# A change to a kernel

A Trainium2 kernel in raw Bass. Each change is traced through the code before it is run; then its result is given, and at the end why.

## The inputs

From the reference program:

~~~python
kernel_name = 'mk_gps_d1_gnn_r16_367c94'
~~~

The reference program's inputs, by name, type and shape:

~~~text
x: float32 [6250, 256]
src: int32 [100000]
dst: int32 [100000]
edge_weight: float32 [100000]
L0_gnn_W: float32 [256, 256]
L0_gnn_b: float32 [256]
L0_gnn_gamma: float32 [256]
L0_gnn_beta: float32 [256]
L0_mix_Wq: float32 [256, 256]
L0_mix_Wkv: float32 [512, 256]
L0_mix_Wproj: float32 [256, 256]
L0_mix_bproj: float32 [256]
L0_ffn_gate_w: float32 [256, 16]
L0_ffn_gate_b: float32 [16]
L0_ffn_w1: float32 [16, 256, 512]
L0_ffn_b1: float32 [16, 512]
L0_ffn_w2: float32 [16, 512, 256]
L0_ffn_b2: float32 [16, 256]
L0_ffn_gamma: float32 [256]
L0_ffn_beta: float32 [256]
~~~

## The kernel

This version passes the check below. Parts that the changes do not touch are left out, as marked.

~~~python
import math
from contextlib import ExitStack
import numpy as np
import concourse.bass as bass
from concourse import mybir
N = 6250
E = 100000
D = 256
P = 128
NT = 49
NP = NT * P
LASTN = N - 48 * P
G = 98
GE = 1024
PAD = G * GE - E
M = 80
RT = 8
RC = RT * P
EXP = 16
CAP = 6528
DROWS = EXP * CAP + P
AROWS = NP + P
ROW = 258
NI = 113
RS = 5
def spread(edges):
    p = min(max(edges / E, 0.0), 1.0)
    return 7.0 * math.sqrt(E * p * (1 - p)) / (E / N)
def plan():
    last = []
    for t in range(NT):
        hi = min(P * (t + 1), N)
        g = 0
        while g < G - 1:
# ... lines 35 to 37 left out
            g += 1
        last.append(g)
    lo, hi, need = [], [], []
    for g in range(G):
        lo.append(P * sum(1 for t in range(NT) if last[t] < g))
        start = GE * g - PAD
        top = start / E * N + spread(start) + M + 8
        tl = min(NT - 1, max(int(math.ceil(top / P)) - 1, 0))
        need.append(tl)
        hi.append(min(P * (tl + 1), NP) - M)
    for g in range(G):
        hi[g] = max(hi[g], lo[g])
    return last, lo, hi, need
LAST, LO, HI, NEED = plan()
class Sem:
    def __init__(self, handle):
        self.handle = handle
        self.count = 0
def build(nc, A, out):
    f32 = mybir.dt.float32
    f16 = mybir.dt.float16
    bf16 = mybir.dt.bfloat16
    i32 = mybir.dt.int32
    u32 = mybir.dt.uint32
    ALU = mybir.AluOpType
    ACT = mybir.ActivationFunctionType
    AX = mybir.AxisListType
    SP, POOL, SC, V, PE = nc.sync, nc.gpsimd, nc.scalar, nc.vector, nc.tensor
    ctx = ExitStack()
    def sb(name, shape, dt):
        return ctx.enter_context(nc.sbuf_tensor(name, shape, dt))
    def dram(name, shape, dt):
        return nc.dram_tensor(name, shape, dt, kind="Internal").ap()
    queue = {"sp": [], "pool": [], "act": [], "dve": [], "pe": []}
    sems = {}
    def sem(name):
        if name not in sems:
            sems[name] = Sem(ctx.enter_context(nc.semaphore("k_" + name)))
        return sems[name]
    def emit(eng, method, args, kw, w, s, by):
        tok = None
        if s is not None:
            q = sem(s)
            q.count += by
            tok = (q, q.count)
            s = q
        queue[eng].append((method, args, kw, [x for x in w if x is not None], s, by))
        return tok
    def dve(method, *args, w=(), s=None, **kw):
        return emit("dve", method, args, kw, w, s, 1)
    def act(method, *args, w=(), s=None, **kw):
        return emit("act", method, args, kw, w, s, 1)
    def pe(method, *args, w=(), s=None, **kw):
        return emit("pe", method, args, kw, w, s, 1)
    def pool(method, *args, w=(), s=None, **kw):
        return emit("pool", method, args, kw, w, s, 1)
    def dma(eng, o, i, w=(), s=None):
        m = {"sp": SP, "act": SC, "pool": POOL}[eng].dma_start
        return emit(eng, m, (o, i), {}, w, s, 16)
    def call(eng, fn, w=(), s=None, by=1):
        return emit(eng, fn, (), {}, w, s, by)
    big = sb("big", [P, 32768], f32)
    big16 = big[:, :].bitcast(f16)
    RA, RB, RCC = 0, NT * 256, 2 * NT * 256
    xa = big[:, RA:RA + NT * 256].rearrange("p (t c) -> p t c", c=256)
    xb = big[:, RB:RB + NT * 256].rearrange("p (t c) -> p t c", c=256)
    yhl = big16[:, 2 * RB:2 * RB + NT * 512].rearrange("p (t c) -> p t c", c=512)
    degrow = big[0:2, RCC:RCC + NP + M]
    wslot = big16.rearrange("p (e c) -> p e c", c=4096)
    rawslot = big[:, :].rearrange("p (e c) -> p e c", c=2048)
    acc = sb("acc", [P, 2, RC + M], f32)
    src = sb("src", [P, G * 8], i32)
    loc = sb("loc", [P, G * 8], f16)
    w12 = sb("w12", [P, 2, G * 8], f16)
    ring = sb("ring", [P, RS, 4, 512], f16)
    oh = sb("oh", [P, 2, 3, 2, M, 4], f16)
    offs = sb("offs", [1, 2, 100], i32)
    flag = sb("flag", [1, 4], i32)
    ident = sb("ident", [P, P], f32)
    ident16 = sb("ident16", [P, P], f16)
    halfi = sb("halfi", [P, P], f32)
    tri = sb("tri", [P, P], f16)
    ones16 = sb("ones16", [P, P], f16)
    iota = sb("iota", [P, M, 4], f16)
    wq = sb("wq", [P, 2, 256], f32)
    wg = sb("wg", [P, 2, 256], f32)
    gw = sb("gw", [P, 2, EXP], f32)
    mm_ = sb("mm", [P, 2, 256], f32)
    ks = sb("ks", [P, 2, P], f32)
    rows3 = sb("rows3", [P, 2, 256], f32)
    bank = sb("bank", [48, 1296], bf16)
    sel = sb("sel", [48, EXP], bf16)
    sel32 = sb("sel32", [48, EXP + 3], f32)
    iota16 = sb("iota16", [P, EXP], u32)
    tokid = sb("tokid", [P, NT], i32)
    tailt = sb("tailt", [P, EXP], f32)
    head = sb("head", [1, EXP], f32)
    stat = sb("stat", [P, 6, NT], f32)
    tinyv = sb("tinyv", [P, 2], f32)
    join = sb("join", [1, 4], f32)
    pscr = sb("pscr", [1, 1], f32)
    seen_tail = sb("seen_tail", [1, EXP], f32)
    misc = sb("misc", [P, 5504], f32)
    misc16 = misc[:, :].bitcast(f16)
    miscf = [0]
    def cut(n):
        a = miscf[0]
        miscf[0] += n
        return misc[:, a:a + n]
    xbuf = [cut(256) for _ in range(2)]
    xtb = [cut(256) for _ in range(2)]
    eb, rb, qb = cut(256), cut(256), cut(256)
    hb, ub, zb = cut(256), cut(256), cut(256)
    t1b, ztb = eb, ub
    rowb = [cut(260) for _ in range(2)]
    small = [cut(96) for _ in range(1)][0]
    itemb = miscf[0]
    itrow = [cut(260) for _ in range(3)]
    izt = [cut(256).bitcast(f16) for _ in range(1)]
    ih = [cut(512).bitcast(f16) for _ in range(1)]
    iy = [cut(256) for _ in range(2)]
    assert miscf[0] - itemb >= 2048 and miscf[0] <= 5504, (miscf[0], itemb)
    isml = sb("isml", [1, 4, 64], f32)
    imax = sb("imax", [1, 4, 8], u32)
    ioff = sb("ioff", [1, 4, 4], i32)
    gmax = sb("gmax", [P, 8], f32)
    gidx = sb("gidx", [P, 8], u32)
    gm = sb("gm", [P, 2, EXP], f16)
    slot = sb("slot", [P, 2], i32)
    pb = [ctx.enter_context(nc.psum_tensor(f"pb{i}", [P, 512], f32)) for i in range(8)]
    ytab = dram("ytab", [NP, 512], f16)
    xtd = dram("xtd", [P, NT * 256], f32)
    accd0 = dram("accd0", [P, NT * 256], f32)
    disp = dram("disp", [DROWS, ROW], f32)
    accd = dram("accd", [AROWS, 256], f32)
    zd = dram("zd", [NP, 256], f32)
    x3 = A["x_pt"].rearrange("p (t c) -> p t c", c=256)
    ringf = ring[:, :, :, :].rearrange("p a b c -> p (a b c)").bitcast(f32)
    dsti = ringf[:, 0:784].bitcast(i32)
    wf = ringf[:, 784:1568]
    tmp = ringf[:, 1568:2352]
    tmp2 = ringf[:, 2352:3136]
    basei = ringf[:, 3136:3234].bitcast(i32)
    lohi = ringf[:, 3234:3430]
    good = ringf[:, 3430:3528]
    cnts = ringf[:, 3528:3626]
    basef = ringf[:, 3626:3724]
    dstf = misc[:, 0:784]
    sw16 = misc16[:, 2 * 784:4 * 784].rearrange("p (a c) -> p a c", a=2)
    t_dst = dma("sp", dsti, A["dstT"], s="ld_dst")
    t_w = dma("act", wf, A["wT"], s="ld_w")
    dma("sp", basei, A["gbase"], s="ld_base")
    t_base = dma("sp", lohi, A["lohi"], s="ld_base")
    t_iota = dma("act", iota[:, :, :], A["iota"], s="ld_iota")
    dma("act", ones16[:, :], A["ones16"], s="ld_iota")
    t_iota = dma("act", ident[:, :], A["ident"], s="ld_iota")
    xtok = []
    for i in range(7):
        xtok.append(dma("sp", xa[:, 7 * i:7 * i + 7, :], x3[:, 7 * i:7 * i + 7, :], s=f"ld_x{i}"))
    t_src = dma("act", src[:, :], A["srcT"], s="ld_src")
    wkv = misc[:, 1568:2592].rearrange("p (h c) -> p h c", h=2)
    wpj = misc[:, 2592:3104].rearrange("p (h c) -> p h c", h=2)
    vb = [misc[:, 3104 + 264 * i:3104 + 264 * i + 264].rearrange("p (h c) -> p h c", h=2) for i in range(2)]
    kb = [misc[:, 3632 + 256 * i:3632 + 256 * i + 256] for i in range(2)]
    ke = [misc[:, 4144 + 256 * i:4144 + 256 * i + 256] for i in range(2)]
    kr = [misc[:, 4656 + 256 * i:4656 + 256 * i + 256] for i in range(2)]
    bmask = misc[:, 5168:5296]
    ctm = misc[:, 5296:5424]
    t_wkv = dma("act", wkv, A["WkvT"], s="ld_wkv")
    for o, n in ((wpj, "WprojT"), (bmask, "bmask"), (wq[:, :, :], "WqT"), (wg[:, :, :], "Wg"),
                 (gw[:, :, :], "gw"), (ident16[:, :], "ident16"), (halfi[:, :], "halfi"), (tri[:, :], "tri"),
                 (rows3[:, :, :], "rows3"), (sel32[:, :], "sel"), (iota16[:, :], "iota16"), (tokid[:, :], "tokid"),
                 (tailt[:, :], "tail0"), (head[:, :], "tail0r"), (tinyv[:, :], "lastv")):
        t_cst = dma("act", o, A[n], s="ld_cst")
    braw = acc[0:48, :, :].rearrange("p a b -> p (a b)")[:, 0:1296]
    bmk = isml[:, :, :]
    t_bank = dma("act", braw, A["biasraw"], s="ld_bank")
    i_ps = pool(POOL.memset, pscr[:, :], 0.0, s="pscr")
    call("act", lambda e: e.preload_act_table_set("natural_log_exp_and_others"))
    i_v = dve(V.memset, vb[0][:, :, 128:130], 1.0, s="vone")
    i_v = dve(V.memset, vb[1][:, :, 128:130], 1.0, s="vone")
    i_deg = dve(V.memset, degrow, 0.0, s="deg0")
    g8 = lambda a: a.rearrange("p (g k) -> p g k", k=8)
    bc8 = lambda a: a.unsqueeze(2).to_broadcast([P, G, 8])
    a0 = dve(V.tensor_copy, basef, basei, w=[t_base], s="ed")
    a1 = dve(V.tensor_copy, dstf, dsti, w=[t_dst], s="ed")
    a2 = dve(V.tensor_tensor, cnts, basef, lohi[:, 0:G], ALU.max, w=[a0], s="ed")
# ... lines 225 to 244 left out
    def window_regs(e, which, g, regs):
        if g % 4 == 0:
            n = min(4, G - g)
            e.reg_load(regs[:n], offs[0:1, which, g:g + n])
    regs = {}
    def get_regs(which):
        if which not in regs:
            regs[which] = [V.alloc_register(name=f"win{which}_{i}") for i in range(4)]
        return regs[which]
    def bounds(which, g):
        if which == 0:
            return LO[g], HI[g]
        return 0, RC - 1
    def window_add(which, g):
        def run(e):
            r = get_regs(which)
            window_regs(e, which, g, r)
            lo, hi = bounds(which, g)
            at = e.snap(r[g % 4], min_val=lo, max_val=hi)
            if which == 0:
                d = degrow[:, bass.ds(at, M)]
                return e.tensor_tensor(out=d, in0=d, in1=pb[g % 2][0:2, 0:M], op=ALU.add)
            d = acc[:, :, bass.ds(at, M)]
            s_ = pb[g % 2][:, 0:2 * M].rearrange("p (h m) -> p h m", h=2)
            return e.tensor_tensor(out=d, in0=d, in1=s_, op=ALU.add)
        return run
    def onehot(g, weighted, free):
        b = g % 2
        lg = loc[:, 8 * g:8 * g + 8].rearrange("p (j k) -> p j k", j=2).unsqueeze(2).to_broadcast([P, 2, M, 4])
        io = iota[:, :, :].unsqueeze(1).to_broadcast([P, 2, M, 4])
        return dve(V.tensor_tensor, oh[:, b, 0], io, lg, ALU.is_equal, w=[free], s="oh0")
    def onehot_w(g, part, eq, free):
        b = g % 2
        wp = w12[:, part, 8 * g:8 * g + 8].rearrange("p (j k) -> p j k", j=2).unsqueeze(2).to_broadcast([P, 2, M, 4])
        return dve(V.tensor_tensor, oh[:, b, 1 + part], oh[:, b, 0], wp, ALU.mult, w=[eq, free], s=f"oh{1 + part}")
    T = {}
    def seq(*gens):
        for g in gens:
            yield from g
    def par(lots):
        live = [[g, n] for g, n in lots]
        while live:
            for it in list(live):
                for _ in range(it[1]):
                    try:
                        next(it[0])
                    except StopIteration:
                        live.remove(it)
                        break
            yield
    def drive(g):
        for _ in g:
            pass
    def deg_groups():
        eqs, mms, adds = {}, {}, {}
        for g in range(G + 1):
            if g < G:
                eqs[g] = onehot(g, False, mms.get(g - 2)) if g else dve(
                    V.tensor_tensor, oh[:, 0, 0], iota[:, :, :].unsqueeze(1).to_broadcast([P, 2, M, 4]),
                    loc[:, 0:8].rearrange("p (j k) -> p j k", j=2).unsqueeze(2).to_broadcast([P, 2, M, 4]),
                    ALU.is_equal, w=[a8, t_iota], s="oh0")
                for j in range(2):
                    for k in range(4):
                        c = 8 * g + 4 * j + k
                        mms[g] = pe(PE.matmul, pb[g % 2][0:2, 0:M], w12[:, :, c], oh[:, g % 2, 0, j, :, k],
                                    start=(j + k == 0), stop=(j * 4 + k == 7),
                                    w=[eqs[g], adds.get(g - 2), a17] if j + k == 0 else [],
                                    s="degmm" if j * 4 + k == 7 else None)
            yield
            if g:
                adds[g - 1] = call("dve", window_add(0, g - 1), w=[mms[g - 1], adds.get(g - 2), i_deg, a7], s="degadd")
            yield
        T["degadd"] = adds[G - 1]
# ... lines 318 to 320 left out
    def newton(v, y, a, b, w, s):
        n0 = dve(V.tensor_tensor, a, y, y, ALU.mult, w=w, s=s)
        n1 = dve(V.tensor_tensor, a, a, v, ALU.mult, w=[n0], s=s)
        n2 = dve(V.tensor_scalar, a, a, -0.5, 1.5, ALU.mult, ALU.add, w=[n1], s=s)
        return dve(V.tensor_tensor, b, y, a, ALU.mult, w=[n2], s=s)
    xn_tok = {}
    def ln_x():
        fr = None
        for i in range(7):
            r = slice(7 * i, 7 * i + 7)
            for j in range(7):
                b0 = dve(V.bn_stats, bns[:, j, :], xa[:, 7 * i + j, :], w=[xtok[i], fr], s="lx")
                yield
                b1 = dve(V.bn_aggr, mv[:, j, :], bns[:, j, :], w=[b0], s="lx")
            c_ = dve(V.tensor_copy, mean[:, r], mv[:, :, 0], w=[b1], s="lx")
            b2 = dve(V.tensor_scalar, vv[:, r], mv[:, :, 1], 1e-5, None, ALU.add, w=[b1], s="lx")
            b3 = act(SC.activation, tA[:, r], vv[:, r], ACT.Ln, w=[b2], s="lxa")
            b4 = act(SC.activation, tB[:, r], tA[:, r], ACT.Exp, scale=-0.5, w=[b3], s="lxa")
            yield
            n0 = dve(V.tensor_tensor, tA[:, r], tB[:, r], tB[:, r], ALU.mult, w=[b4], s="lx")
            yield
            n1 = dve(V.tensor_tensor, tA[:, r], tA[:, r], vv[:, r], ALU.mult, w=[n0], s="lx")
            yield
            n2 = dve(V.tensor_scalar, tA[:, r], tA[:, r], -0.5, 1.5, ALU.mult, ALU.add, w=[n1], s="lx")
            yield
            n3 = dve(V.tensor_tensor, rstd[:, r], tB[:, r], tA[:, r], ALU.mult, w=[n2], s="lx")
            yield
            n4 = dve(V.scalar_tensor_tensor, nm[:, r], mean[:, r], -1.0, rstd[:, r], ALU.mult, ALU.mult, w=[n3, c_], s="lx")
            fr = b1
            for j in range(7):
                t = 7 * i + j
                xn_tok[t] = act(SC.activation, xa[:, t, :], xa[:, t, :], ACT.Identity, bias=nm[:, t:t + 1],
                                scale=rstd[:, t:t + 1], w=[n4, b1], s="xn")
                yield
    xt_tok, xst = {}, {}
    def attn_sums():
        kfree, ctxm = {}, {}
        for t in range(NT):
            while t not in xn_tok:
                yield
            n = LASTN if t == NT - 1 else P
            for h in range(2):
                tp = pe(PE.transpose, pb[2][:, h * 128:h * 128 + 128], xa[:, t, h * 128:h * 128 + 128], ident[:, :],
                        w=[xn_tok[t], xt_tok.get(t - 1), t_iota], s="atp")
            xt_tok[t] = act(SC.activation, xb[:, t, :], pb[2][:, 0:256], ACT.Copy, w=[tp], s="axt")
            T["xn_tp", t] = tp
            yield
            kv = pb[3 + t % 2]
            for h in range(2):
                m_ = pe(PE.matmul, kv[:, :], xb[:, t, h * 128:h * 128 + 128], wkv[:, h, :], start=(h == 0), stop=(h == 1),
                        w=[xt_tok[t], t_wkv, kfree.get(t - 2)], s="akv")
            b = t % 2
            e0 = act(SC.activation, ke[b], kv[:, 0:256], ACT.Exp, w=[m_, T.get(("k2", t - 2))], s="ake")
            r0 = act(SC.activation, kr[b], kv[:, 0:256], ACT.Relu, w=[m_], s="ake")
            v0 = act(SC.activation, vb[b][:, :, 0:128], kv[:, 256:512].rearrange("p (h c) -> p h c", h=2), ACT.Copy,
                     w=[m_, ctxm.get(t - 2)], s="ake")
            kfree[t] = v0
            yield
            k2 = dve(V.scalar_tensor_tensor, kb[b], ke[b], 1.0, kr[b], ALU.min, ALU.add, w=[r0, ctxm.get(t - 2), p0], s="ak2")
            T["k2", t] = k2
            for h in range(2):
                ctxm[t] = pe(PE.matmul, pb[5 + h][:, 0:130], kb[b][0:n, h * 128:h * 128 + 128], vb[b][0:n, h, 0:130],
                             start=(t == 0), stop=(t == NT - 1), w=[k2, v0, i_v], s="actx")
            if t % 7 == 6:
                i = t // 7
                xst[i] = dma("sp", xtd[:, 7 * i * 256:(7 * i + 7) * 256], big[:, RB + 7 * i * 256:RB + (7 * i + 7) * 256],
                             w=[xt_tok[t]], s=f"st_xt{i}")
            yield
        T["ctx"] = ctxm[NT - 1]
    def attn_mats():
        kfr = None
        for h in range(2):
            m0 = dve(V.tensor_tensor, ctm, pb[5 + h][:, 0:128], bmask, ALU.mult, w=[T["ctx"], t_cst, kfr], s="am")
            m1 = dve(V.tensor_scalar, ks[:, h, :], bmask, pb[5 + h][:, 128:129], None, ALU.mult, w=[T["ctx"]], s="am")
            yield
            m2 = pe(PE.transpose, pb[2][:, 0:128], ctm, ident[:, :], w=[m0, xt_tok[NT - 1], T.get("mevac")], s="amp")
            yield
            m3 = dve(V.tensor_copy, kb[0][:, 0:128], pb[2][:, 0:128], w=[m2, T["ctx"], T.get("mmm")], s="am")
            T["mt"] = m3
            yield
            m4 = pe(PE.matmul, pb[2][:, 256:512], kb[0][:, 0:128], wpj[:, h, :], start=True, stop=True,
                    w=[m3, T.get("mevac")], s="amp")
            T["mmm"] = m4
            yield
            kfr = m5 = dve(V.tensor_copy, mm_[:, h, :], pb[2][:, 256:512], w=[m4], s="am")
            T["mevac"] = m5
        T["attn"] = m5
    def bias_bank():
        scl = ((0, 512, 16.0), (512, 768, 256.0), (1024, 1280, 0.5))
        tk = None
        for a, b, f in scl:
            tk = dve(V.tensor_scalar, braw[:, a:b], braw[:, a:b], f, None, ALU.mult, w=[t_bank], s="bb")
        msk = sel32[:, EXP:EXP + 3]
        dve(V.tensor_copy, sel[:, :], sel32[:, 0:EXP], w=[t_cst], s="bb")
        tm = dve(V.tensor_scalar, rows3[:, 1, :], rows3[:, 1, :], 0.5, None, ALU.mult, w=[t_cst], s="bb")
        q1 = hb[0:48, :]
        for a in range(0, 1296, 216):
            r = slice(a, a + 216)
            p1 = eb[0:48, 0:108].bitcast(bf16)
            p2 = eb[0:48, 108:216].bitcast(bf16)
            p3 = ub[0:48, 0:108].bitcast(bf16)
            rr = q1[:, 0:216]
            k0 = dve(V.tensor_copy, p1, braw[:, r], w=[tk], s="bb")
            yield
            k1 = dve(V.tensor_tensor, rr, braw[:, r], p1, ALU.subtract, w=[k0], s="bb")
            yield
            k2 = dve(V.tensor_copy, p2, rr, w=[k1], s="bb")
            yield
            k3 = dve(V.tensor_tensor, p3, rr, p2, ALU.subtract, w=[k2], s="bb")
            yield
            k4 = dve(V.tensor_scalar, rr, p1, msk[:, 0:1], None, ALU.mult, w=[tm, k3], s="bb")
            yield
            k5 = dve(V.scalar_tensor_tensor, rr, p2, msk[:, 1:2], rr, ALU.mult, ALU.add, w=[k4], s="bb")
            yield
            tk = dve(V.scalar_tensor_tensor, bank[:, r], p3, msk[:, 2:3], rr, ALU.mult, ALU.add, w=[k5], s="bb")
            yield
        T["bank"] = tk
    drive(par([(deg_groups(), 2), (ln_x(), 2), (attn_sums(), 1)]))
    F = {}
    for n in ("gena", "genb", "genc", "gend", "gene"):
        for ph in (0, 1):
            sem(n + str(ph))
    NB = 13
    s_iota = misc16[:, 2 * 3104:2 * 3104 + 512]
    s_oh = [misc16[:, 2 * 3104 + 512 * (1 + i):2 * 3104 + 512 * (2 + i)] for i in range(2)]
    s_off = misc[:, 3872:3885]
    s_dl = misc[:, 3888:3901]
    s_w = misc16[:, 2 * 3904:2 * 3904 + 2]
    s_wf = misc[:, 3908:3910]
    s_idx = misc[:, 3912:3913].bitcast(i32)
    s_g = misc16[:, 2 * 3920:2 * 3920 + 512]
    def cw(b):
        return min(512, NP - 512 * b)
    def slow(ph, ready):
        sa, sbb, sc_, sd_, se_ = (sems[n + str(ph)].handle for n in ("gena", "genb", "genc", "gend", "gene"))
        def on_sp(e):
            f = e.value_load(flag[0:1, 0:1], min_val=0, max_val=1)
            with e.If(f):
                e.dma_start(s_iota, A["iota512"]).then_inc(sa, 16)
                e.dma_start(s_off, A["off13"]).then_inc(sa, 16)
                e.wait_ge(sa, 32)
        def on_dve(e):
            f = e.value_load(flag[0:1, 0:1], min_val=0, max_val=1)
            with e.If(f):
                e.wait_ge(sa, 32)
                with e.Fori(0, G * 8) as i:
                    e.wait_ge(sc_, i * NB + 1)
                    e.tensor_scalar(s_dl, s_off, dstf[:, bass.ds(i, 1)], None, ALU.add).then_inc(sbb, 1)
                    e.tensor_copy(s_w, sw16[:, :, bass.ds(i, 1)].rearrange("p a b -> p (a b)")).then_inc(sbb, 1)
                    if ph:
                        e.tensor_copy(s_wf, sw16[:, :, bass.ds(i, 1)].rearrange("p a b -> p (a b)")).then_inc(sbb, 1)
                        e.tensor_copy(s_idx, src[:, bass.ds(i, 1)]).then_inc(sbb, 1)
                    nb_ = 4 if ph else 2
                    per = nb_ + NB * (3 if ph else 2)
                    e.wait_ge(sbb, i * per + nb_)
                    for b in range(NB):
                        c = cw(b)
                        if ph:
                            for j in range(2):
                                e.tensor_scalar(s_oh[j][:, 0:c], s_iota[:, 0:c], s_dl[:, b:b + 1], s_wf[:, j:j + 1],
                                                ALU.is_equal, ALU.mult).then_inc(sd_, 1)
                            e.wait_ge(sc_, i * NB + b + 2)
                            for h in range(2):
                                o_ = xa[:, 4 * b:4 * b + c // P, h * 128:h * 128 + 128]
                                e.tensor_tensor(out=o_, in0=o_,
                                                in1=pb[2 + h][:, 0:c].rearrange("p (t c) -> p t c", c=128),
                                                op=ALU.add).then_inc(sbb, 1)
                            e.tensor_copy(join[0:1, 1:2], flag[0:1, 0:1]).then_inc(sbb, 1)
                            e.wait_ge(sbb, i * per + nb_ + 3 * (b + 1))
                        else:
                            e.tensor_scalar(s_oh[0][:, 0:c], s_iota[:, 0:c], s_dl[:, b:b + 1], None,
                                            ALU.is_equal).then_inc(sd_, 1)
                            e.wait_ge(sc_, i * NB + b + 2)
                            o_ = degrow[:, 512 * b:512 * b + c]
                            e.tensor_tensor(out=o_, in0=o_, in1=pb[7][0:2, 0:c], op=ALU.add).then_inc(sbb, 1)
                            e.tensor_copy(join[0:1, 1:2], flag[0:1, 0:1]).then_inc(sbb, 1)
                            e.wait_ge(sbb, i * per + nb_ + 2 * (b + 1))
        def on_pe(e):
            f = e.value_load(flag[0:1, 0:1], min_val=0, max_val=1)
            with e.If(f):
                e.sem_inc(sc_, 1)
                with e.Fori(0, G * 8) as i:
                    nb_ = 4 if ph else 2
                    per = nb_ + NB * (3 if ph else 2)
                    if ph:
                        e.wait_ge(se_, i * 16 + 16)
                    for b in range(NB):
                        c = cw(b)
                        e.wait_ge(sbb, i * per + nb_ + (3 if ph else 2) * b)
                        if ph:
                            e.wait_ge(sd_, (i * NB + b + 1) * 2)
                            for h in range(2):
                                for q, (yp, wp) in enumerate(((0, 0), (1, 0), (0, 1))):
                                    m_ = e.matmul(pb[2 + h][:, 0:c], s_g[:, yp * 256 + h * 128:yp * 256 + h * 128 + 128],
                                                  s_oh[wp][:, 0:c], start=(q == 0), stop=(q == 2))
                            m_.then_inc(sc_, 1)
                        else:
                            e.wait_ge(sd_, i * NB + b + 1)
                            e.matmul(pb[7][0:2, 0:c], s_w, s_oh[0][:, 0:c], start=True, stop=True).then_inc(sc_, 1)
        def on_pool(e):
            f = e.value_load(flag[0:1, 0:1], min_val=0, max_val=1)
            with e.If(f):
                with e.Fori(0, G * 8) as i:
                    per = 4 + NB * 3
                    e.wait_ge(sc_, i * NB + 1)
                    e.wait_ge(sbb, i * per + 4)
                    e.tensor_tensor(out=pscr[:, :], in0=pscr[:, :], in1=pscr[:, :], op=ALU.add)
                    e.indirect_dma_start(s_g, None, ytab, bass.IndirectOffsetOnAxis(ap=s_idx, axis=0)).then_inc(se_, 16)
                    e.wait_ge(se_, i * 16 + 16)
        call("sp", on_sp, w=ready)
        call("dve", on_dve, w=ready)
        ready = ready + [i_ps]
        call("pe", on_pe, w=ready)
        if ph:
            call("pool", on_pool, w=ready)
        return dve(V.tensor_copy, join[0:1, 2:3], flag[0:1, 0:1], s="join")
    drive(attn_mats())
    j0 = slow(0, [T["degadd"], a15, T["attn"], t_ed])
    ones2 = sb("ones2", [2, 1], f32)
    o2 = dve(V.memset, ones2[:, :], 1.0, s="ones2")
    for t in range(NT):
        dm = pe(PE.matmul, pb[7][:, t:t + 1], degrow[:, t * P:t * P + P], ones2[:, :], start=True, stop=True,
                w=[j0, o2], s="dgt")
    dg = sb("dg", [P, 4, NT], f32)
    deg, dinv, dup, ddn = (dg[:, i, :] for i in range(4))
    d0 = dve(V.tensor_scalar, deg, pb[7][:, 0:NT], 1.0, None, ALU.add, w=[dm], s="dgv")
    d1 = act(SC.activation, dup, deg, ACT.Ln, w=[d0], s="dga")
    d2 = act(SC.activation, ddn, dup, ACT.Exp, scale=-0.5, w=[d1], s="dga")
    d3 = newton(deg, ddn, dup, dinv, [d2], "dgv")
    d4 = dve(V.tensor_scalar, dup, dinv, 64.0, None, ALU.mult, w=[d3], s="dgv")
    t_dn = dve(V.tensor_scalar, ddn, dinv, 1.0 / 64, None, ALU.mult, w=[d3], s="dgv")
    ytoks, yst = {}, []
    for t in range(NT):
        ya = act(SC.activation, yhl[:, t, 0:256], xa[:, t, :], ACT.Copy, scale=dup[:, t:t + 1],
                 w=[d4, xst[t // 7], xn_tok[t]], s="yhi")
        ytoks[t] = dve(V.scalar_tensor_tensor, yhl[:, t, 256:512], xa[:, t, :], dup[:, t:t + 1], yhl[:, t, 0:256],
                       ALU.mult, ALU.subtract, w=[ya, d4], s="ylo")
        if t % 7 == 6:
            i = t // 7
            yst.append(dma("sp", ytab.rearrange("(t p) c -> p t c", p=P)[:, 7 * i:7 * i + 7, :], yhl[:, 7 * i:7 * i + 7, :],
                           w=[ytoks[t]], s=f"st_y{i}"))
    gat, gfree = {}, {}
    def gather(c):
        q = c // 4
        r = q % RS
        gat[q] = emit("pool", POOL.indirect_dma_start,
                      (ring[:, r, c % 4, :], None, ytab, bass.IndirectOffsetOnAxis(ap=src[:, c:c + 1], axis=0)), {},
                      yst + [t_src, t_ed, gfree.get(q - RS)], f"ga{r}", 16)
    FIRST = RS * 4
    for c in range(2, FIRST):
        gather(c)
    ytp, yev = {}, {}
    for t in range(NT):
        b = 2 + t % 2
        for h in range(2):
            for part in range(2):
                ytp[t] = pe(PE.matmul, pb[b][:, h * 128:h * 128 + 128],
                            yhl[:, t, part * 256 + h * 128:part * 256 + h * 128 + 128], ident16[:, :],
                            start=(part == 0), stop=(part == 1),
                            w=[ytoks[t], t_cst, yev.get(t - 2), T["attn"]], s="ytp")
        if t % 2:
            yev[t] = act(SC.activation, xa[:, t, :], pb[b][:, 0:256], ACT.Copy, w=[ytp[t], ytoks[t], T["xn_tp", t]], s="yeva")
        else:
            yev[t] = dve(V.tensor_copy, xa[:, t, :], pb[b][:, 0:256], w=[ytp[t], ytoks[t], T["xn_tp", t]], s="yevd")
    j1 = slow(1, [yev[NT - 1], yev[NT - 2], t_src] + yst)
    ast = []
    for i in range(7):
        ast.append(dma("sp", accd0[:, 7 * i * 256:(7 * i + 7) * 256], big[:, 7 * i * 256:(7 * i + 7) * 256],
                       w=[j1, yev[NT - 1], yev[NT - 2]], s=f"st_a{i}"))
    drive(bias_bank())
    m_ext = dve(V.memset, acc[:, :, :], 0.0, w=[T["bank"]], s="ext")
    slab = {}
    def load_slab(t):
        r = t % RT
        slab[t] = dma("sp", acc[:, :, r * P:r * P + P], accd0[:, t * 256:t * 256 + 256].rearrange("p (h c) -> p h c", h=2),
                      w=[ast[t // 7], T.get(("gnn", t - RT)), m_ext], s=f"slab{r}")
    for t in range(4):
        load_slab(t)
    nslab = [4]
    eqt, w1t, w2t, agg, addt = {}, {}, {}, {}, {}
    addt[-1] = m_ext
    def edge_steps(g):
        for r in range(16):
            if r == 0 and g == 0:
                prep(0, 0), prep(0, 1), prep(0, 2)
            if g + 1 < G and r in (3, 7, 11):
                prep(g + 1, (3, 7, 11).index(r))
            if r % 2 == 0:
                c = 8 * g + r // 2
                if c + FIRST - 0 < G * 8 and c >= 0:
                    T["next_gather"] = c
                products(g, r // 2)
                q = (8 * g + r // 2) // 4
                if (8 * g + r // 2) % 4 == 3:
                    for k in range(4):
                        cc = 4 * (q + RS) + k
                        if cc < G * 8:
                            pend.append(cc)
            if pend and r % 2 == 1:
                gather(pend.pop(0))
            if r == 6 and g > 0:
                add_group(g - 1)
            yield
    pend = []
    def prep(g, part):
        if part == 0:
            eqt[g] = onehot(g, True, None)
        else:
            (w1t if part == 1 else w2t)[g] = onehot_w(g, part - 1, eqt[g], agg.get(g - 2))
    def products(g, k8):
        c = 8 * g + k8
        q = c // 4
        j, k = k8 // 4, k8 % 4
        r = q % RS
        first, last = (k8 == (2 if g == 0 else 0)), (k8 == 7)
        if c < 2:
            return
        for h in range(2):
            for i, (yp, wp) in enumerate(((0, 0), (1, 0), (0, 1))):
                end = last and h == 1 and i == 2
                tk = pe(PE.matmul, pb[g % 2][:, h * M:h * M + M],
                        ring[:, r, k8 % 4, yp * 256 + h * 128:yp * 256 + h * 128 + 128],
                        oh[:, g % 2, 1 + wp, j, :, k], start=(first and h == 0 and i == 0), stop=(last and i == 2),
                        skip_group_check=True,
                        w=[gat[q], w1t[g], w2t[g], addt.get(g - 2)],
                        s=("agg" if end else ("rfree" if (h == 1 and i == 2 and c % 4 == 3) else None)))
                if h == 1 and i == 2 and c % 4 == 3:
# ... lines 648 to 650 left out
    def add_group(g):
        addt[g] = call("dve", window_add(1, g), w=[agg[g], addt[g - 1], slab[NEED[g]], slab[max(NEED[g] - 1, 0)]], s="add")
    wready = {}
    def stage_of(e):
        if e < 14:
            return rawslot[:, 14 + e % 2, :]
        return misc[:, itemb:itemb + 2048]
    def weights():
        started = {}
        used = {}
        def load(e):
            st = stage_of(e)
            prev = used.get(e - 2) if e < 14 else used.get(e - 1) if e == 15 else used.get(13)
            w = [prev, j1] + ast + yst
            dma("sp", st[:, 0:1024], A["w1p"][e], w=w, s=f"ld_wt{e % 2}")
            started[e] = dma("sp", st[:, 1024:2048], A["w2p"][e], w=w, s=f"ld_wt{e % 2}")
        load(0)
        load(1)
        for e in range(EXP):
# ... lines 670 to 673 left out
            for u in range(4):
# ... lines 675 to 679 left out
                else:
                    v_ = wslot[:, e, 2048 + (u - 2) * 1024:2048 + (u - 1) * 1024].rearrange("p (f q c) -> p f q c", f=2, q=2)
                    hi_o, lo_o = v_[:, :, 0, :], v_[:, :, 1, :]
                    rr = raw.rearrange("p (f c) -> p f c", f=2)
                h_ = act(SC.activation, hi_o, rr, ACT.Copy, scale=16.0, w=[started[e]] + ast + yst + [used.get(13), used.get(12)], s="whi")
                yield
                lo = dve(V.scalar_tensor_tensor, lo_o, rr, 16.0, hi_o, ALU.mult, ALU.subtract, w=[h_], s="wlo")
# ... lines 687 to 696 left out
    def load_tile(t):
        b = t % 2
        ld_t[t] = dma("sp", xtb[b], xtd[:, t * 256:t * 256 + 256], w=[xst[t // 7], T.get(("xt_free", t - 2)), j1, T["bank"]], s=f"lt{b}")
        ld_x[t] = dma("sp", xbuf[b], A["x_pt"][:, t * 256:t * 256 + 256], w=[T.get(("x_free", t - 2)), j1, T["bank"]], s=f"lx{b}")
# ... lines 701 to 719 left out
    scat = {}
    zst, zpst = {}, {}
    def token_tile(t):
        b = t % 2
        b0 = 0
        xt, xr = xtb[b], xbuf[b]
        QD, GZ, TP = pb[2], pb[3], pb[4]
# ... lines 727 to 787 left out
        yield
        k3 = dve(V.scalar_tensor_tensor, zb, ub, 0.0, GZ[:, 256:512], ALU.max, ALU.add, w=[k2, zm, T.get(("zst", t - 1))], s="tz")
        T["zfree"] = k3
        T["zst", t] = zst[t] = dma("sp", zd[t * P:t * P + P, :], zb, w=[k3], s="st_z")
        yield
        for _ in rs_chain(zb, "z", [k3], 16):
# ... lines 794 to 873 left out
    def pads(e):
        h = sems["padd"].handle
        rg = [e.alloc_register(name=f"pad{i}") for i in range(4)]
        for a in range(0, EXP, 4):
            e.reg_load(rg, offs[0:1, 0, a:a + 4])
            for i in range(4):
                at = e.snap(rg[i], min_val=(a + i) * CAP, max_val=(a + i) * CAP + 48 * P)
                e.dma_start(disp[bass.ds(at, 384), :].rearrange("(j p) c -> p j c", p=P),
                            padrow[:, 0:ROW].unsqueeze(1).to_broadcast([P, 3, ROW])).then_inc(h, 16)
        return None
    def item(k):
        b3, b4 = k % 3, k % 4
        IT, H, O = pb[5], pb[6], pb[7][:, 0:256]
        it = itrow[b3]
# ... lines 888 to 905 left out
        def load(e):
            at = e.value_load(ioff[0:1, b4, 0:1], min_val=0, max_val=EXP * CAP - P)
            return e.dma_start(it[:, 0:ROW], disp[bass.ds(at, P), :])
# ... lines 909 to 944 left out
        def layer2(e):
            ex = e.value_load(imax[0:1, b4, 0:1], min_val=0, max_val=EXP - 1)
            e.matmul(O, sel[:, bass.ds(ex, 1)].to_broadcast([48, P]), bank[:, 512:768], start=True, stop=False)
            last = None
            for f in range(4):
                for q, (wp, hp) in enumerate(((0, hh), (0, hl), (1, hh))):
                    o_ = 2048 + f * 512 + wp * 256
                    last = e.matmul(O, hp[:, f * 128:f * 128 + 128],
                                    wslot[:, bass.ds(ex, 1), o_:o_ + 256].rearrange("p a b -> p (a b)"),
                                    start=False, stop=(f == 3 and q == 2))
            return last
# ... lines 956 to 966 left out
    def cum(t):
        if t >= NT - 1:
            return 82
        return max(0, min(2 * t - 13, 3 * (t - 11)))
    class Lane:
        def __init__(self):
            self.gens = []
        def step(self, n=1):
            for _ in range(n):
                while self.gens:
                    try:
                        next(self.gens[0])
                        break
                    except StopIteration:
                        self.gens.pop(0)
    tiles, items, wlane = Lane(), [], Lane()
    wlane.gens.append(weights())
    nitem = [0]
    state = {"t": 0, "done": -1}
    def tile_wrap(t):
        load_tile(t) if t not in ld_t else None
        if t + 1 < NT:
            load_tile(t + 1)
        yield
        yield from token_tile(t)
        T["zdone", 0] = zpst[t - t % 2]
        T["zdone", 1] = zpst[t if t % 2 else max(t - 1, 0)]
        state["done"] = t
    live = []
    def step_items(limit):
        want = cum(state["done"]) if state["done"] >= 0 else 0
        if state["done"] >= NT - 1:
            want = NI
        while len(live) < limit and nitem[0] < want:
            live.append([item(nitem[0]), 0])
            nitem[0] += 1
            break
        for i, it in enumerate(list(live)):
            if i and it[1] + 9 > live_prev:
                live_prev = it[1]
                continue
            try:
                next(it[0])
                it[1] += 1
            except StopIteration:
                live.remove(it)
                it[1] = 10 ** 6
            live_prev = it[1]
    for g in range(G):
        while state["t"] < NT and LAST[state["t"]] < g - 1:
            tiles.gens.append(tile_wrap(state["t"]))
            state["t"] += 1
        while nslab[0] < NT and (nslab[0] <= max(NEED[g], NEED[min(g + 2, G - 1)])):
            if nslab[0] >= RT and ("gnn", nslab[0] - RT) not in T:
                tiles.step()
                continue
            load_slab(nslab[0])
            nslab[0] += 1
        es = edge_steps(g)
        for r in range(16):
            next(es)
            tiles.step(1)
            if len(tiles.gens) > 1 or g % 1 == 0:
                tiles.step(1)
            wlane.step()
            step_items(3)
    add_group(G - 1)
    while wlane.gens:
        wlane.step()
    while pend:
        gather(pend.pop(0))
    while state["t"] < NT:
        tiles.gens.append(tile_wrap(state["t"]))
        state["t"] += 1
    while tiles.gens or live or nitem[0] < NI:
        tiles.step(1)
        step_items(3)
    fa = big[:, 0:NT * 256].rearrange("p (t c) -> p t c", c=256)
    fz = big[:, NT * 256:2 * NT * 256].rearrange("p (t c) -> p t c", c=256)
    gbt = misc[:, itemb:itemb + 512].rearrange("p (a c) -> p a c", a=2)
    fin = [T["l2"], T["sadd", NI - 1], T["sadd", NI - 2]]
    t_gb = dma("act", gbt, A["rowsf"], w=fin, s="ld_wkv")
    accv = accd[0:NP, :].rearrange("(t p) c -> p t c", p=P)
    zv = zd.rearrange("(t p) c -> p t c", p=P)
    ftok = []
    for i in range(7):
        r = slice(7 * i, 7 * i + 7)
        ta = dma("sp", fa[:, r, :], accv[:, r, :], w=fin + [T["zpst", NT - 1], T["zpst", NT - 2]], s=f"ld_x{i}")
        tz = dma("act", fz[:, r, :], zv[:, r, :], w=fin + [T["zst", NT - 1]], s=f"st_y{i}")
        ftok.append((ta, tz))
    ofin = []
    for i in range(7):
        r = slice(7 * i, 7 * i + 7)
        ta, tz = ftok[i]
        n = 6 if i == 6 else 7
        for j in range(7):
            t = 7 * i + j
            zz = pool(POOL.tensor_tensor, out=fz[:, t, :], in0=fz[:, t, :], in1=gbt[:, 1, :], op=ALU.add, w=[tz, t_gb], s="fzb")
        fr = None
        for j in range(7):
            t = 7 * i + j
            b0 = dve(V.bn_stats, bns[:, j, :], fa[:, t, :], w=[ta, fr], s="lx")
        for j in range(7):
            b1 = dve(V.bn_aggr, mv[:, j, :], bns[:, j, :], w=[b0, T.get("fnm")], s="lx")
        b2 = dve(V.tensor_scalar, vv[:, r], mv[:, :, 1], 1e-5, None, ALU.add, w=[b1], s="lx")
        b3 = act(SC.activation, tA[:, r], vv[:, r], ACT.Ln, w=[b2], s="lxa")
        b4 = act(SC.activation, tB[:, r], tA[:, r], ACT.Exp, scale=-0.5, w=[b3], s="lxa")
        n3 = newton(vv[:, r], tB[:, r], tA[:, r], rstd[:, r], [b4], "lx")
        n4 = dve(V.scalar_tensor_tensor, nm[:, r], mv[:, :, 0], -1.0, rstd[:, r], ALU.mult, ALU.mult, w=[n3], s="lx")
        T["fnm"] = n4
        for j in range(7):
            t = 7 * i + j
            c0 = act(SC.activation, fa[:, t, :], fa[:, t, :], ACT.Identity, bias=nm[:, t:t + 1], scale=rstd[:, t:t + 1],
                     w=[n4, b0], s="xn")
            T["fap", t] = c0
        for j in range(7):
            t = 7 * i + j
            c1 = dve(V.tensor_tensor, fa[:, t, :], fa[:, t, :], gbt[:, 0, :], ALU.mult, w=[T["fap", t], t_gb], s="oh1")
            T["fmu", t] = c1
        for j in range(7):
            t = 7 * i + j
            c2 = dve(V.tensor_tensor, fa[:, t, :], fa[:, t, :], fz[:, t, :], ALU.add, w=[T["fmu", t], zz], s="oh2")
        if i < 6:
            ofin.append(dma("sp", out[7 * i * P:(7 * i + 7) * P, :].rearrange("(t p) c -> p t c", p=P), fa[:, r, :], w=[c2], s=f"st_xt{i}"))
        else:
            ofin.append(dma("sp", out[42 * P:48 * P, :].rearrange("(t p) c -> p t c", p=P), fa[:, 42:48, :], w=[c2], s=f"st_xt{i}"))
            ofin.append(dma("act", out[48 * P:N, :], fa[0:LASTN, 48, :], w=[c2], s="st_a0"))
    call("sp", lambda e: None, w=ofin + [t_trz])
    with ctx:
        blk = ctx.enter_context(nc.Block())
        def play(eng, e):
            seen = {}
            for method, args, kw, w, s, by in queue[eng]:
                for q, v in w:
                    if seen.get(id(q), 0) < v:
                        e.wait_ge(q.handle, v)
                        seen[id(q)] = v
                try:
                  if args or kw:
                    ins = method(*args, **kw)
                  else:
                    ins = method(e)
                except Exception:
                    print(eng, method, args, kw, s and [k for k in sems if sems[k] is s]); raise
                if s is not None and by:
                    ins.then_inc(s.handle, by)
        @blk.sync
        def _(e):
            play("sp", e)
        @blk.gpsimd
        def _(e):
            play("pool", e)
        @blk.scalar
        def _(e):
            play("act", e)
        @blk.vector
        def _(e):
            play("dve", e)
        @blk.tensor
        def _(e):
            play("pe", e)
def pack(inputs):
    f4 = np.float32
    g = {k: np.ascontiguousarray(v) for k, v in inputs.items()}
    x = np.zeros((NP, D), f4)
    x[:N] = g["x"]
    a = {"x_pt": x.reshape(NT, P, D).transpose(1, 0, 2).reshape(P, NT * D)}
    for name, key in (("srcT", "src"), ("dstT", "dst"), ("wT", "edge_weight")):
        v = np.zeros(G * GE, g[key].dtype)
        v[PAD:] = g[key]
        a[name] = v.reshape(G * 8, P).T
        if key == "dst":
            a["gbase"] = np.broadcast_to(v.reshape(G, GE)[:, 0], (P, G))
    half = lambda m: m.reshape(2, P, -1).transpose(1, 0, 2)
    a["WqT"] = half(g["L0_mix_Wq"].T)
    a["WkvT"] = half(g["L0_mix_Wkv"].T)
    a["WprojT"] = half(g["L0_mix_Wproj"].T)
    a["Wg"] = half(g["L0_gnn_W"])
    a["gw"] = half(g["L0_ffn_gate_w"])
    a["w1p"] = g["L0_ffn_w1"].reshape(EXP, 2, P, 512).transpose(0, 2, 1, 3).reshape(EXP, P, 1024)
    a["w2p"] = g["L0_ffn_w2"].reshape(EXP, 4, P, 256).transpose(0, 2, 1, 3).reshape(EXP, P, 1024)
    b = np.zeros((3, EXP, 1296), f4)
    b[:, :, 0:512] = g["L0_ffn_b1"]
    b[:, :, 512:768] = g["L0_ffn_b2"]
    b[:, 0, 768:1024] = g["L0_mix_bproj"]
    b[:, 0, 1024:1280] = g["L0_gnn_beta"]
    b[:, 0, 1280:1296] = g["L0_ffn_gate_b"]
    a["biasraw"] = b.reshape(48, 1296)
    a["rows3"] = np.broadcast_to(np.stack([g["L0_gnn_b"], g["L0_gnn_gamma"]]), (P, 2, 256))
    a["rowsf"] = np.broadcast_to(np.stack([g["L0_ffn_gamma"], g["L0_ffn_beta"]]), (P, 2, 256))
    eye = np.eye(P, dtype=f4)
    a["ident"] = eye
    a["ident16"] = eye.astype(np.float16)
    a["halfi"] = eye * f4(0.5)
    a["tri"] = np.triu(np.ones((P, P), np.float16), 1)
    a["ones16"] = np.ones((P, P), np.float16)
    a["iota"] = np.broadcast_to(np.arange(M, dtype=np.float16)[None, :, None], (P, M, 4))
    a["lohi"] = np.broadcast_to(np.array(LO + HI, f4), (P, 2 * G))
    a["sel"] = np.concatenate([np.tile(np.eye(EXP), (3, 1)), np.kron(np.eye(3), np.ones((16, 1)))], 1).astype(f4)
    a["iota16"] = np.broadcast_to(np.arange(EXP, dtype=np.uint32), (P, EXP))
    a["tokid"] = (np.arange(NT)[None, :] * P + np.arange(P)[:, None]).astype(np.int32)
    t0 = (np.arange(EXP) * CAP).astype(f4)
    a["tail0"] = np.broadcast_to(t0, (P, EXP))
    a["tail0r"] = t0[None]
    lv = np.zeros((P, 2), f4)
    lv[:LASTN, 0] = 1.0
    lv[LASTN:, 1] = EXP * CAP + np.arange(LASTN, P)
    a["lastv"] = lv
    a["trash"] = (NP + np.arange(P)).astype(np.int32)[:, None]
    a["iota512"] = np.broadcast_to(np.arange(512, dtype=np.float16), (P, 512))
    a["off13"] = np.broadcast_to(-512.0 * np.arange(13), (P, 13)).astype(f4)
    a["bmask"] = np.kron(np.eye(4), np.ones((32, 32))).astype(f4)
    return {k: np.ascontiguousarray(v) for k, v in a.items()}
def kernel(**inputs):
    import concourse.bacc as bacc
    from concourse.bass_utils import run_bass_kernel_spmd
    nc = bacc.Bacc("TRN2", target_bir_lowering=False, num_devices=1, dynamic_dma_scratch_size=4096)
    arrays, aps = {}, {}
    for name, v in pack({k: np.asarray(v) for k, v in inputs.items()}).items():
        arrays["in_" + name] = v
        aps[name] = nc.dram_tensor("in_" + name, v.shape, mybir.dt.from_np(v.dtype), kind="ExternalInput").ap()
    out = nc.dram_tensor("out_0", (N, D), mybir.dt.float32, kind="ExternalOutput").ap()
    build(nc, aps, out)
    r = run_bass_kernel_spmd(nc, [arrays], core_ids=[0])
    return r.results[0]["out_0"]
~~~

## The check

Each version is built for the chip and then run in the instruction-level simulator with its race detector on. The run must end, and the outputs must be finite and agree with the reference within bounds. A version can fail by a data race, a semaphore race, a deadlock, NaN or inf, wrong values, a read of memory that it has not written, or a refusal by the build. The simulator fills memory that was never written with NaN and refuses most reads of bytes that still belong to an earlier tile.

## Change 1, to the kernel above

~~~diff
--- before.py
+++ after.py
@@ -135,7 +135,7 @@
     stat = sb("stat", [P, 6, NT], f32)
     tinyv = sb("tinyv", [P, 2], f32)
     join = sb("join", [1, 4], f32)
-    pscr = sb("pscr", [1, 1], f32)
+    pscr = sb("pscr", [1, 2], f32)
     seen_tail = sb("seen_tail", [1, EXP], f32)
     misc = sb("misc", [P, 5504], f32)
     misc16 = misc[:, :].bitcast(f16)
@@ -437,7 +437,7 @@
         T["bank"] = tk
     drive(par([(deg_groups(), 2), (ln_x(), 2), (attn_sums(), 1)]))
     F = {}
-    for n in ("gena", "genb", "genc", "gend", "gene"):
+    for n in ("gena", "genb", "genc", "gend", "gene", "genf"):
         for ph in (0, 1):
             sem(n + str(ph))
     NB = 13
@@ -452,7 +452,7 @@
     def cw(b):
         return min(512, NP - 512 * b)
     def slow(ph, ready):
-        sa, sbb, sc_, sd_, se_ = (sems[n + str(ph)].handle for n in ("gena", "genb", "genc", "gend", "gene"))
+        sa, sbb, sc_, sd_, se_, sf_ = (sems[n + str(ph)].handle for n in ("gena", "genb", "genc", "gend", "gene", "genf"))
         def on_sp(e):
             f = e.value_load(flag[0:1, 0:1], min_val=0, max_val=1)
             with e.If(f):
@@ -520,11 +520,13 @@
         def on_pool(e):
             f = e.value_load(flag[0:1, 0:1], min_val=0, max_val=1)
             with e.If(f):
+                e.sem_inc(sf_, 1)
                 with e.Fori(0, G * 8) as i:
                     per = 4 + NB * 3
                     e.wait_ge(sc_, i * NB + 1)
                     e.wait_ge(sbb, i * per + 4)
-                    e.tensor_tensor(out=pscr[:, :], in0=pscr[:, :], in1=pscr[:, :], op=ALU.add)
+                    e.wait_ge(sf_, i + 1)
+                    e.tensor_tensor(out=pscr[:, 0:1], in0=pscr[:, 1:2], in1=pscr[:, 1:2], op=ALU.add).then_inc(sf_, 1)
                     e.indirect_dma_start(s_g, None, ytab, bass.IndirectOffsetOnAxis(ap=s_idx, axis=0)).then_inc(se_, 16)
                     e.wait_ge(se_, i * 16 + 16)
         call("sp", on_sp, w=ready)
@@ -558,7 +560,8 @@
         if t % 7 == 6:
             i = t // 7
             yst.append(dma("sp", ytab.rearrange("(t p) c -> p t c", p=P)[:, 7 * i:7 * i + 7, :], yhl[:, 7 * i:7 * i + 7, :],
-                           w=[ytoks[t]], s=f"st_y{i}"))
+                           w=[ytoks[t]], s="st_y"))
+    yst = yst[-1:]
     gat, gfree = {}, {}
     def gather(c):
         q = c // 4
@@ -1052,7 +1055,7 @@
     for i in range(7):
         r = slice(7 * i, 7 * i + 7)
         ta = dma("sp", fa[:, r, :], accv[:, r, :], w=fin + [T["zpst", NT - 1], T["zpst", NT - 2]], s=f"ld_x{i}")
-        tz = dma("act", fz[:, r, :], zv[:, r, :], w=fin + [T["zst", NT - 1]], s=f"st_y{i}")
+        tz = dma("act", fz[:, r, :], zv[:, r, :], w=fin + [T["zst", NT - 1]], s=f"st_a{i}")
         ftok.append((ta, tz))
     ofin = []
     for i in range(7):
@@ -1090,7 +1093,7 @@
             ofin.append(dma("sp", out[7 * i * P:(7 * i + 7) * P, :].rearrange("(t p) c -> p t c", p=P), fa[:, r, :], w=[c2], s=f"st_xt{i}"))
         else:
             ofin.append(dma("sp", out[42 * P:48 * P, :].rearrange("(t p) c -> p t c", p=P), fa[:, 42:48, :], w=[c2], s=f"st_xt{i}"))
-            ofin.append(dma("act", out[48 * P:N, :], fa[0:LASTN, 48, :], w=[c2], s="st_a0"))
+            ofin.append(dma("act", out[48 * P:N, :], fa[0:LASTN, 48, :], w=[c2], s="st_y"))
     call("sp", lambda e: None, w=ofin + [t_trz])
     with ctx:
         blk = ctx.enter_context(nc.Block())
~~~

### Trace

1. The hunks in order.
 - H1: `pscr` grows from `[1, 1]` to `[1, 2]` f32.
 - H2: the name `"genf"` joins the list, so semaphores `genf0` and `genf1` are made.
 - H3: `slow` unpacks a sixth handle, `sf_`.
 - H4: `on_pool` adds `e.sem_inc(sf_, 1)`, a wait `e.wait_ge(sf_, i + 1)`, new operands `pscr[:, 0:1]` and `pscr[:, 1:2]`, and `.then_inc(sf_, 1)`.
 - H5: the seven stores into `ytab` share `st_y` instead of `st_y0..6`, and `yst = yst[-1:]` follows the loop.
 - H6: the final `zv` loads move from `st_y{i}` to `st_a{i}`.
 - H7: the last output DMA moves from `st_a0` to `st_y`.

2. H1, space and initialisation. The growth is 4 bytes per partition. Printed tensors: `big` 131072, `acc` 8832, `src` 3136, `loc` 1568, `w12` 3136, `ring` 20480, `oh` 7680, `misc` 22016, and the smaller ones bring the sum to about 217012 bytes. The active 224 KiB is 229376, less the 4096 given as `dynamic_dma_scratch_size`, which is 225280. About 8 KiB remains, less tensors in the left-out lines, so the exact total cannot be formed; 4 bytes is small against it. Does anyone write column 1 before it is read? `pool(POOL.memset, pscr[:, :], 0.0, s="pscr")` takes the whole tensor, and `ready = ready + [i_ps]` stands before `call("pool", on_pool, w=ready)`. Column 1 is written and waited for.

3. H2 and H3, names. The handle tuple has six names on the left and six strings on the right. `sem(n + str(ph))` creates both phases before `slow` is called, so `sems["genf0"]` and `sems["genf1"]` exist. In phase 0 `sf_` is unused, since `on_pool` is queued only under `if ph`. Semaphore count: seven `st_y*` names go, one `st_y` and two `genf*` come, four fewer in all. The limit moves further away.

4. H4, trips by hand with the flag set. Before the loop `sem_inc` gives `sf_` = 1. At i=0, wait ≥ 1 is met; `tensor_tensor` completes and gives 2. At i=1, wait ≥ 2 is met only by trip 0's completion. At i=400, wait ≥ 401 needs the 400 earlier completions. At the last trip, i=783, the wait is 784 and the final value is 785. Can the wait starve? Each wait depends on an earlier Pool instruction already issued, so there is no cycle. The neighbours `wait_ge(sc_, i * NB + 1)` and `wait_ge(sbb, i * per + 4)` are unchanged, and PE's first `sem_inc(sc_, 1)` and DVE's four increments still meet them at i=0.

5. H4, memory. Each trip writes column 0 and reads column 1, so the read no longer touches the written byte. The two writes of successive trips are ordered by the completion increment. Both inputs and the output are SBUF, f32, one partition, which GpSimd may access. With the flag clear, neither the increment nor the wait executes, and nothing else waits on `sf_`. No unordered pair appears here.

6. H5, the shared semaphore. `emit` does `q.count += by`, so the tokens are 16, 32, 48, 64, 80, 96, 112. DMAs finish independently on up to 16 engines; the Trainium skill's DMA page warns that with two DMAs in flight on one semaphore, a lower threshold can be filled by a later DMA's early completions. Is an intermediate value waited on? The list `yst` is not used as a wait inside the loop over `t`; the loop only appends. After it, `yst = yst[-1:]` leaves only (st_y, 112). Seven DMAs of 16 total exactly 112, and the only other user of `st_y` in the printed lines is the output DMA in H7. So 112 requires every part of all seven stores, whatever their completion order.

7. H5, indentation and scope. If the cut lay inside the loop, the list would still hold the last store; it stands at function level, after the `for t` body. `gather`, `load` and `weights` read `yst` as a closure when called later, and see the one-element list. `[...] + yst` and `ast + yst` still concatenate lists. Do early readers of `ytab` lose anything? `gather(2)` waits `yst + [t_src, t_ed, ...]`, now 112, which covers stores 0 to 6. The overwriting of `yhl` by the weight conversion into `wslot` waits `ast + yst` too, so reuse of that region still comes after all seven reads. A use by index in the left-out lines of `weights` or `products` cannot be seen.

8. H5, are the seven stores themselves correctly gated? Store i waits `ytoks[7i+6]`, one DVE token on `ylo`, with `ylo` itself waiting for `ya`. That token is cumulative over the DVE queue and is unchanged.

9. H6, counts. `ast[i]` takes `st_a{i}` to 16; `tz` takes it to 32. Could a `tz` increment meet a wait for 16? SP's waits at 16 come from `load_slab` and the weight loads. Slabs are needed by `add_group`, then by the token tiles and items that `fin` depends on; `tz` waits for `fin` and `zst[48]`. ACT's own waits at 16 precede `tz` on the same queue. `play`'s `seen` map holds 16 for ACT and `tz`'s consumer asks for 32 on Pool, so that wait is emitted. All of `ast` landed before `fin`, so 32 means the full `tz`. The links inside `item` and `token_tile` are left out, but the same `fin` gated the former arrangement for `ld_x{i}`, which is also reused from 16 to 32.

10. H6 against the old H7 use: if `st_a0` had kept the output DMA it would have gone to 48; it was moved away, so `st_a0` ends at 32 with one waited user at a time.

11. H7, counts. The last ACT DMA raises `st_y` from 112 to 128 and `ofin` waits for 128 on SP. It is gated by `c2`, which follows every final load, hence every gather and every wait on 112. SP's `seen` value for `st_y` is 112 at most, so the wait for 128 is emitted. Both `st_y` users never overlap in flight.

12. Weighing. The riskiest access is the first gather of `ytab` after a single wait on `st_y`; it is closed by the total 7 × 16 = 112 and by `yst = yst[-1:]`, which removes every partial threshold. The Pool loop has a sound seed and a one-step chain. The remaining doubt is only in left-out lines. The forecast is that the version passes.

Verdict before the run: it passes the check (chance of passing: 91 in 100).

### Result

The version passed the check.

## Why change 1 passed

A near version failed with a semaphore race:

~~~text
SemaphoreRace: Pool (I-2725) waits for semaphore $160 k_st_y >= 16, which can be met by SP (I-97) (incremented it to 16) and also by SP (I-101) (incremented it to 48): on hardware the wait may pass after either.
~~~

From that version to this one:

~~~diff
--- before.py
+++ after.py
@@ -562,4 +562,5 @@
             yst.append(dma("sp", ytab.rearrange("(t p) c -> p t c", p=P)[:, 7 * i:7 * i + 7, :], yhl[:, 7 * i:7 * i + 7, :],
                            w=[ytoks[t]], s="st_y"))
+    yst = yst[-1:]
     gat, gfree = {}, {}
     def gather(c):
~~~

The place most easily broken is the single semaphore `st_y` shared by the seven `ytab` stores. `emit` counts 16 per store, so the tokens are 16, 32, 48, 64, 80, 96 and 112. Without `yst = yst[-1:]`, the first `yst` entry makes its consumers wait for 16. The near version's message names this: the Pool wait `k_st_y >= 16` (I-2725, likely at the first `gather`) can be met by SP I-97 or by SP I-101, which took the count to 48.

The added line is the whole difference between the two versions. It leaves one token, 112, and 7 × 16 = 112, so every increment of all seven stores must have arrived, in whatever order they finish. The deciding rule is stated by the message for the checker. The skill's DMA page gives the chip's reason: DMAs in flight on one semaphore can fill a lower threshold before the earlier one has landed.

The cut comes after the loop, where `yst` is only appended to, and before `gather`, `slow(1, ...)` and the weight loads use it. The later output DMA reaches 128 behind `c2`, and its `ofin` wait asks for the full 128. The final `zv` loads use `st_a{i}`, going from 16 to 32 behind `fin`.

The trace in hindsight. The forecast was right. Steps 6 and 7 decided it: the seven tokens up to 112, the full sum and the position of the cut. The recounts agree: 217012 bytes for the printed tensors with the larger `pscr`, four fewer semaphores, `sf_` ending at 785, `st_y` at 128. Step 7 did not list `slow(1, ...)` among the users of `yst`; it too gets the full 112. Steps 7 and 9 leaned on left-out lines of `weights`, `item` and `token_tile`. The pass settles in the simulator that the reused `st_a{i}` and `st_y` raise no race on the path that ran. Whether the `If(f)` branch with the `sf_` chain was entered is not shown; that part rests on the code.

To carry over. When several DMAs in flight are moved onto one semaphore, list every threshold waited on and check that only the sum of all their increments is used, and that later reuse of the semaphore is ordered after those waits or after the increments they count.
